# A change to a kernel

A Trainium2 kernel in raw Bass for eight cores. Each change is traced through the code before it is run; then its result is given, and at the end why.

## The inputs

From the reference program:

~~~python
kernel_name = 'mk_prb_d1_jaxref_1024_d97e8e'
~~~

The reference program's inputs, by name, type and shape, before any split over the cores:

~~~text
L0_attn_x: float32 [16, 2048, 1024]
L0_attn_in_proj_w: float32 [2048, 1024]
L0_attn_in_proj_b: float32 [2048]
L0_attn_delta_proj_w: float32 [1024, 1024]
L0_attn_a_log: float32 [1024, 16]
L0_attn_b_proj_w: float32 [128, 1024]
L0_attn_b_proj_b: float32 [128]
L0_attn_c_param: float32 [1024, 16]
L0_attn_conv_w: float32 [1024, 1, 4]
L0_attn_conv_b: float32 [1024]
L0_ffn_w_shared_in: float32 [1024, 2048]
L0_ffn_w_shared_out: float32 [1024, 1024]
L0_ffn_w1_shared: float32 [1024, 2048]
L0_ffn_w2: float32 [8, 1024, 1024]
L0_ffn_w_gate: float32 [1024, 8]
L0_ffn_gate_bias: float32 [8]
~~~

## The kernel

This version passes the check below. Parts that the changes do not touch are left out, as marked.

~~~python
import math
import numpy as np
from contextlib import ExitStack
import concourse.bass as bass
import concourse.mybir as mybir
from concourse.bass_utils import run_bass_kernel_spmd
F32 = mybir.dt.float32
BF16 = mybir.dt.bfloat16
U32 = mybir.dt.uint32
AF = mybir.ActivationFunctionType
ALU = mybir.AluOpType
AX = mybir.AxisListType
NCORES = 8
D = 1024
TC = 512
NCH = 8
NTOK = NCH * TC
NST = 16
KCV = 4
E = 8
NSCAN = 128 * NCH
R_DA = 3
R_DB = 5
R_H = 8
R_REP = 8
R_PC = 5
R_BANK = 4
R_Z = 5
GS = 23
NB = NTOK * 2 // 128 + E - 1
ES = 16
LROWS = E * NTOK // 128 + 8
CADD = 4
DIR = 4
N_HW = 26
DU_DVE = 6
E0 = 688
E_STEP = 8
E_IN = 41
STAGE7 = 128 * 7
Q0 = -160
PE_US = {"v": 2.1, "u": 1.9, "si": 1.9, "hd": 1.9, "dl": 1.9, "cv": 1.2, "ou": 2.9,
         "xt": 0.8, "lt": 0.6, "bp": 1.9, "gt": 0.9, "rk": 1.2, "xe": 0.8, "em": 1.9}
SLOT_US = 1.6
ROOM = [q for q in range(78, 900) if not 74 <= q % 128 < 94]
def tile_room(n):
    return ROOM.index(132) + 61 * (DIR - 1) + 14 * (n - 4 * DIR)
def tile_slot(n):
    return ROOM[tile_room(n)]
def wanted_items():
    w = []
    for c in range(NCH):
        b = 128 * c
        for g in range(8):
            w.append((b + ((2, 13, 27, 43, 60, 75, 95, 105) if c else
                           (8, 14, 22, 46, 58, 66.6, 95, 105))[g], "v", (c, g)))
        for n in range(16):
# ... lines 58 to 94 left out
    w.sort(key=lambda x: x[0])
    return w
def build_plan():
    pe, act, dve, pool, sp = [], [], [], [], []
    done = {}
    a_at, v_at, p_at, du_at = {}, {}, {}, {}
    free_at = []
    now = -1000.0
    def on_act(slot, key):
        a_at[key] = slot
        act.append((slot, key))
        return slot
    def on_dve(slot, key):
        v_at[key] = slot
        dve.append((slot, key))
        return slot
    def on_pool(slot, key):
        p_at[key] = slot
        pool.append((slot, key))
        return slot
# ... lines 115 to 126 left out
    for want, kind, args in wanted_items():
# ... lines 128 to 141 left out
        elif kind in ("bp", "dl", "cv"):
# ... lines 143 to 250 left out
        key = ("z",) + divmod(n, 8)
# ... lines 252 to 270 left out
        t1 = done[("em", e - 2, 1)] + 1 if e >= 2 else t0
        on_pool(t1, ("w2", e))
    t0 = v_at[("g", NCH - 1, 21)] + 1
    for s in range(ES):
        on_dve(t0 + s, ("et", s))
    on_pool(max(t0 + ES + 1, p_at[("sc", NCH - 1, 3, 1)] + 3), ("ent", 0))
    assert p_at[("ent", 0)] + 4 <= E0 - 16, p_at[("ent", 0)]
    sp.append((a_at[("xn", NCH - 1, 3)] + 2, ("econ",)))
    for n in range(32):
        on_pool(140 + 15 * n, ("w2c", n))
    for n in range(32 - N_HW):
        on_pool(14 + 9 * n, ("wc", n))
    for n in range(4):
        on_pool((20, 36, 52, 76)[n], ("w1c", n))
    for n in range(4 * CADD, 4 * NCH):
        sp.append((tile_slot(n) + 7, ("xcp", n)))
    for c in range(DIR, NCH):
        sp.append((max(128 * (c - 1) - 2, a_at[("xt", c, 3)] + 4), ("xr", c)))
    sp.append((100, ("init",)))
    pieces = []
    for slot, key in pe:
        if key[0] == "v":
            pieces.append((key[2], key, key))
        elif key[0] == "si":
            pieces.append((8 + 2 * key[2] + key[3], key, key))
        elif key[0] == "ou" and key[3] == 0:
            for kp in range(4):
                pieces.append((24 + 4 * key[2] + kp, key, ("ou", key[1], key[2], 3)))
    for n, (src, first, final) in enumerate(pieces):
        s = done[pieces[n - R_PC][2]] + 1 if n >= R_PC else -100
        if n < N_HW:
            s = on_act(math.floor(max(s, done[first] - 7)), ("wc", n))
            sp.append((s + 1, ("wb", n)))
            sp.append((a_at[("wc", n - 4)] + 1 if n >= 4 else -107, ("ws", n)))
        else:
            if n < 40:
                s = max(s, done[first] - 11)
            sp.append((s, ("pc", n)))
    for r in range(32 * NCH):
        c, cb = divmod(r, 32)
        s = du_at[(c, cb // 4)] + 4
        if r >= R_REP:
            pc, pcb = divmod(r - R_REP, 32)
            s = max(s, 128 * pc + 16 * (pcb // 4) + 12 + pcb % 4)
        sp.append((s, ("rep", r)))
    for n in range(8 * NCH):
# ... lines 317 to 322 left out
        lst.sort(key=lambda x: x[0])
    return pe, act, dve, pool, sp, pieces
PE_L, ACT_L, DVE_L, POOL_L, SP_L, PIECES = build_plan()
Q1 = max(lst[-1][0] for lst in (PE_L, ACT_L, DVE_L, POOL_L)) + 2
assert min(lst[0][0] for lst in (PE_L, ACT_L, DVE_L, POOL_L)) >= Q0
def by_slot(lst):
    d = {}
    for slot, key in lst:
        d.setdefault(slot, []).append(key)
    return d
PE_AT, ACT_AT, DVE_AT, POOL_AT = (by_slot(x) for x in (PE_L, ACT_L, DVE_L, POOL_L))
TANH = [key for _, key in ACT_L if key[0] in ("ct", "vt", "st", "ht")]
TANH_N = {key: n for n, key in enumerate(TANH)}
PIECE_OF = {}
# ... lines 337 to 341 left out
PC_COUNT = {}
for _n in range(N_HW, len(PIECES)):
    PC_COUNT[_n] = 1 + sum(_m % R_PC == _n % R_PC for _m in range(N_HW, _n))
WC_ORDER = list(dict.fromkeys(_p[0] for _p in PIECES))
assert WC_ORDER[:N_HW] == [_p[0] for _p in PIECES[:N_HW]]
PE_N = {key: n for n, (_, key) in enumerate(PE_L)}
LN_FIRST = [("de", c, 0) for c in range(NCH)]
LN_FINAL = [("dl", c, 7) for c in range(NCH)]
# ... lines 350 to 356 left out
def hd_index(c, i, h):
    return (4 * c + i) * 2 + h
def bank_done(key):
    kind, a = key[0], key[1:]
# ... lines 361 to 387 left out
def tanh_done(key):
    kind, a = key[0], key[1:]
    if kind == "ct":
        return "dv_cv", 8 * a[0] + a[1] + 1
    if kind == "vt":
        return "dv_v", 8 * a[0] + a[1] + 1
    if kind == "st":
        return "dv_s", 8 * a[0] + a[1] + 1
    return "dv_hs", hd_index(*a) + 1
def piece_done(n):
    key = PIECES[n][2]
    a = key[1:]
    if key[0] == "v":
        return "pe_v", 8 * a[0] + a[1] + 1
    if key[0] == "si":
        return "pe_si", 16 * a[0] + 2 * a[1] + a[2] + 1
    return "pe_ou", 8 * a[0] + 4 * a[1] + a[2] + 1
ADD_WAIT, ADD_DONE = {}, {}
N_ADD = [0, 0]
# ... lines 407 to 420 left out
STT_POS = [0] * (NSCAN // 4)
for _n, _i in enumerate(k[1] for _, k in ACT_L if k[0] == "stt"):
    STT_POS[_i] = _n + 1
def ost_done(n):
    if n < 8 * CADD:
        return ("os0", "os1")[n % 2], 16 * (n // 2 + 1)
    return ("ob0", "ob1")[n % 2], 16 * (n // 2 + 1 - 4 * CADD)
def eadd_done(e, hh):
    return ADD_DONE[("eadd", e, hh if e >= E_IN else -1)]
def tile_order(s):
    return s // 2 + (s % 2) * ((NB + 1) // 2)
G_POS = {}
# ... lines 433 to 437 left out
K_ID, K_AL, K_CC, K_CM, K_WC, K_BS, K_TR, K_M = 0, 128, 256, 384, 416, 448, 960, 1088
NSET = 1090
P_BIU, P_BBP, P_GB, P_IO, P_TK, P_RUN, P_NH = 0, 8, 9, 17, 25, 57, 65
NPER = 66
T_LT, T_IB, T_KC, T_P, T_E0, T_O = 0, 64, 64 + NB, 96 + NB, 97 + NB, 105 + NB
NTAB = 106 + NB
# ... lines 444 to 454 left out
    def cols(w):
        k, m = w.shape
        return np.ascontiguousarray(
            w.reshape(8, 128, m // 128, 128).transpose(2, 1, 0, 3).reshape(m // 128, 128, 1024))
# ... lines 459 to 471 left out
    w1 = ww1.reshape(8, 128, 2, 2, 512).transpose(3, 2, 1, 0, 4)
# ... lines 473 to 518 left out
def build():
    nc = bass.Bass("TRN2", target_bir_lowering=False, dynamic_dma_scratch_size=4096)
    def din(name, shape):
        return nc.dram_tensor(name, shape, F32, kind="ExternalInput").ap()
    def dint(name, shape, dt):
        return nc.dram_tensor(name, shape, dt, kind="Internal").ap()
    x_h = din("x", [NTOK, D])
    wu_h, wd_h = din("wu", [8, 128, 1024]), din("wd", [8, 128, 1024])
    wst_h, wbp_h, wgt_h = din("wst", [32, 128, 1024]), din("wbp", [128, 8, 128]), din("wgt", [128, 8, 8])
    w1_h, w2_h = din("w1", [4, 128, 4096]), din("w2", [1024, 8192])
    kset_h, kper_h, ktab_h = din("kset", [128, NSET]), din("kper", [128, NPER]), din("ktab", [128, NTAB])
    lst0_h, zero_h = din("lst0", [LROWS, 128, 2]), din("zero", [128, D])
    out_h = nc.dram_tensor("out", [NTOK + 128, D], F32, kind="ExternalOutput").ap()
    wsb_h = dint("wsb", [32, 128, 1024], BF16)
    w2b_h = dint("w2b", [1024, 8192], BF16)
    dud_h = dint("dud", [2, 1024, 2, TC], BF16)
    bd_h = dint("bd", [2, 128, TC], BF16)
    xs_h = dint("xs", [4 * (NCH - DIR), 128, 1024], BF16)
    hid_h = dint("hid", [NTOK + 128, 512], F32)
    lst_h = dint("lst", [LROWS * 128, 2], F32)
    sem_names = """
    sx0 sx1 s_ks s_kp s_kt s_wu0 s_wu1 s_wd0 s_wd1 s_wbp s_wgt s_w10 s_w11 s_w12 s_w13 s_wc ws0 ws1 ws2 ws3 wb0 wb1 wb2 wb3 wb4 sx2 sx3 s_xs xr0 xr1 s_w2c s_xcp s_pad s_lst
    pc0 pc1 pc2 pc3 pc4 rp0 rp1 rp2 rp3 rp4 rp5 rp6 rp7 br0 br1 s_bst os0 os1 ob0 ob1 s_xa s_dst0 s_dst1 us0 us1
    sc0 sc1 hs0 hs1 s_ent gt0 gt1 wl0 wl1 s_ad0 s_ad1
    s_scan s_exp s_dbu
    pe_y pe_xt pe_u pe_bp pe_gt pe_rk pe_dl pe_cv pe_v pe_si pe_hd pe_ou pe_lt pe_xe pe_em
    ac_set ac_wc ac_wu ac_xn ac_xt ac_u ac_bp ac_ge ac_de ac_dl ac_ct ac_vt ac_st ac_ht ac_stt ac_ou ac_xe ac_em
    dv_set dv_wu dv_bn dv_gl dv_g dv_du dv_cv po_du dv_v dv_z dv_s dv_m dv_hs dv_hm dv_et dv_tk
    po_set po_lx po_ln po_halo
    """.split()
    with ExitStack() as ctx:
        en = ctx.enter_context
        def T(name, shape, dt):
            return en(nc.sbuf_tensor(name, shape, dt))
        win = T("win", [128, 8, 8, 128], BF16)
        wdl = T("wdl", [128, 8, 8, 128], BF16)
        w1 = T("w1s", [128, 4, 8, 512], BF16)
        wbp = T("wbps", [128, 8, 128], BF16)
        wgt = T("wgts", [128, 8, 8], BF16)
        cdiag = T("cdiag", [128, 32, 128], BF16)
        csel = T("csel", [128, 128, 32], BF16)
# ... lines 560 to 572 left out
        smid = T("smid", [128, 8, TC], BF16)
# ... lines 574 to 578 left out
        ring = T("ring", [128, R_PC, 1024], BF16)
# ... lines 580 to 621 left out
        run = kper[:, P_RUN:P_RUN + 8]
        iob = kper[:, P_IO:P_IO + 8]
        pA = en(nc.psum_tensor("pA", [128, R_DA, TC], F32))
        pY = en(nc.psum_tensor("pY", [128, TC], F32))
        pG = en(nc.psum_tensor("pG", [128, R_BANK, TC], F32))
        SEM = {n: en(nc.semaphore(n)) for n in sem_names}
        S = type("SS", (), SEM)
        pcs = [S.pc0, S.pc1, S.pc2, S.pc3, S.pc4]
        rps = [S.rp0, S.rp1, S.rp2, S.rp3, S.rp4, S.rp5, S.rp6, S.rp7]
        brs, uss, scs = [S.br0, S.br1], [S.us0, S.us1], [S.sc0, S.sc1]
        hss, oss, obs, ads = [S.hs0, S.hs1], [S.os0, S.os1], [S.ob0, S.ob1], [S.s_ad0, S.s_ad1]
        gts, wls, sxs = [S.gt0, S.gt1], [S.wl0, S.wl1], [S.sx0, S.sx1]
        wss = [S.ws0, S.ws1, S.ws2, S.ws3]
        wbs = [S.wb0, S.wb1, S.wb2, S.wb3, S.wb4]
        w1f = w1[:, 3].rearrange("p k m -> p (k m)").bitcast(F32)
        stage = [hrow[:].rearrange("p a f -> p (a f)"), ost[:].rearrange("p a f -> p (a f)"),
                 w1f[:, 0:1024], w1f[:, 1024:2048]]
        repf = rep[:, 0:4].rearrange("p r a f -> p (r a f)").bitcast(F32)
        xrs = [S.xr0, S.xr1]
        dsts, w1s = [S.s_dst0, S.s_dst1], [S.s_w10, S.s_w11, S.s_w12, S.s_w13]
        def du_done(n):
            return (S.dv_du, n + 1 - 8 * DU_DVE) if n >= 8 * DU_DVE else (S.po_du, n + 1)
        def tile_of(n):
            return xnT[:, n // 4 % 2, n % 4] if n < 4 * DIR else xf[:]
        def xtok_of(n):
            return repf[:, 1024 * (n - 2):1024 * (n - 1)] if n in (2, 3) else xtok[:, n % 2, :]
        def x_here(n):
            if n in (2, 3):
                return (S.sx2, S.sx3)[n - 2], 16
            return sxs[n % 2], 16 * max(n // 2, 1)
        def off(ap):
            return bass.IndirectOffsetOnAxis(ap=ap, axis=0)
        with nc.Block("prog") as blk:
            @blk.sync
            def _(s):
                s.dma_start(xtok[:, 0, :], x_h[0:128, :]).then_inc(S.sx0, 16)
                s.dma_start(xtok[:, 1, :], x_h[128:256, :]).then_inc(S.sx1, 16)
                s.dma_start(kper[:], kper_h).then_inc(S.s_kp, 16)
                s.dma_start(xtok_of(2), x_h[256:384, :]).then_inc(S.sx2, 16)
                s.dma_start(xtok_of(3), x_h[384:512, :]).then_inc(S.sx3, 16)
                s.dma_start(kset, kset_h).then_inc(S.s_ks, 16)
                for a in range(2):
                    s.dma_start(wuf[:, 4 * a:4 * a + 4, :], wu_h[4 * a:4 * a + 4].rearrange("g p f -> p g f")
                                ).then_inc([S.s_wu0, S.s_wu1][a], 16)
                s.dma_start(lst_h.rearrange("(a b) f -> a (b f)", b=128),
                            lst0_h.rearrange("a b f -> a (b f)")).then_inc(S.s_lst, 16)
                for slot, key in SP_L:
                    kind = key[0]
                    if kind == "x":
                        n = 4 * key[1] + key[2]
                        if n < 4:
                            continue
                        s.wait_ge(S.ac_xn, n - 1)
                        s.dma_start(xtok[:, n % 2, :], x_h[128 * n:128 * (n + 1), :]
                                    ).then_inc(sxs[n % 2], 16)
                    elif kind == "xcp":
                        n = key[1]
                        s.dma_start(out_h[128 * n:128 * (n + 1), :], x_h[128 * n:128 * (n + 1), :]
                                    ).then_inc(S.s_xcp, 16)
                    elif kind == "ws":
                        n = key[1]
                        if n < 4:
                            s.wait_ge(S.dv_wu, 4)
                            s.wait_ge(S.ac_wu, 4)
                        else:
                            s.wait_ge(S.ac_wc, n - 3)
                        s.dma_start(stage[n % 4], wst_h[WC_ORDER[n]]).then_inc(wss[n % 4], 16)
                    elif kind == "wb":
                        n = key[1]
                        s.wait_ge(S.ac_wc, n + 1)
                        s.dma_start(wsb_h[WC_ORDER[n]], ring[:, n % R_PC, :]).then_inc(wbs[n % R_PC], 16)
                    elif kind == "pc":
                        n = key[1]
                        src = PIECES[n][0]
                        nm, val = piece_done(n - R_PC)
                        s.wait_ge(SEM[nm], val)
                        if n - R_PC < N_HW:
                            s.wait_ge(wbs[n % R_PC], 16 * ((n - R_PC) // R_PC + 1))
                        if n < 64:
                            k = WC_ORDER.index(src)
                            if k < N_HW:
                                s.wait_ge(wbs[k % R_PC], 16 * (k // R_PC + 1))
                            else:
                                s.wait_ge(S.s_wc, 16 * (32 - N_HW))
                        s.dma_start(ring[:, n % R_PC, :], wsb_h[src]).then_inc(pcs[n % R_PC], 16)
                    elif kind == "xs":
                        n = key[1]
                        s.wait_ge(S.ac_xt, n + 1)
                        s.dma_start(xs_h[n - 4 * DIR], xf[:].rearrange("p k m -> p (k m)")).then_inc(S.s_xs, 16)
                    elif kind == "xr":
                        c = key[1]
                        s.wait_ge(S.s_xs, 16 * 4 * (c + 1 - DIR))
                        s.wait_ge(S.pe_v, 8 * (c - 1))
                        s.wait_ge(S.pe_si, 16 * (c - 1))
# ... lines 716 to 736 left out
                    elif kind == "dst":
# ... lines 738 to 741 left out
                        s.dma_start(dud_h[c % 2, 512 * hf:512 * (hf + 1), 0, :]
                                    .rearrange("(g p) f -> p g f", p=128),
                                    dlt[:, 4 * hf:4 * hf + 4, :]).then_inc(dsts[hf], 16)
                    elif kind == "ust":
                        c, g = key[1:]
# ... lines 747 to 752 left out
                    elif kind == "init":
                        s.dma_start(hid_h[NTOK:NTOK + 128, :], zero_h[:, 0:512]).then_inc(S.s_pad, 16)
                        s.dma_start(out_h[NTOK:NTOK + 128, :], zero_h).then_inc(S.s_pad, 16)
                    elif kind == "ost":
                        c, hh, i = key[1:]
# ... lines 758 to 768 left out
                    elif kind == "rep":
# ... lines 770 to 779 left out
                        if j == 0:
                            s.wait_ge(dsts[g // 4], 16 * (c + 1))
                            s.wait_ge(uss[(8 * c + g) % 2], 16 * ((8 * c + g) // 2 + 1))
                        src = dud_h[c % 2, 32 * cb:32 * (cb + 1)].rearrange("d a f -> d (a f)")
# ... lines 784 to 786 left out
                    else:
                        s.wait_ge(S.ac_xn, 4 * NCH)
                        s.dma_start(ktab, ktab_h).then_inc(S.s_kt, 16)
                s.wait_ge(S.s_xcp, 64 * (NCH - CADD))
                s.wait_ge(S.s_pad, 32)
                s.wait_ge(S.os0, 64 * CADD)
                s.wait_ge(S.os1, 64 * CADD)
# ... lines 794 to 799 left out
            def _(sc):
                sc.preload_act_table_set("exp_and_others")
                sc.wait_ge(S.s_ks, 16)
                sc.activation(acol[:], kset[:, K_AL:K_AL + 128], AF.Exp).then_inc(S.ac_set, 1)
                sc.wait_ge(S.ac_set, 1)
                sc.mul(acol[:], acol[:], -1.0).then_inc(S.ac_set, 1)
                sc.activation(idb[:], kset[:, K_ID:K_ID + 128], AF.Copy).then_inc(S.ac_set, 1)
                sc.activation(trib[:], kset[:, K_TR:K_TR + 128], AF.Copy).then_inc(S.ac_set, 1)
                sc.activation(idf[:], kset[:, K_ID:K_ID + 128], AF.Copy).then_inc(S.ac_set, 1)
                sc.wait_ge(S.s_kp, 16)
                sc.mul(kper[:, P_BBP:P_BBP + 1], kper[:, P_BBP:P_BBP + 1], 0.5).then_inc(S.ac_set, 1)
                def exp_of(k):
# ... lines 812 to 824 left out
                def bank(key):
                    return pG[:, PE_N[key] % R_BANK, :]
                def tanh_of(key, item, sem):
                    n = TANH_N[key]
                    if n >= 2:
                        nm, val = tanh_done(TANH[n - 2])
                        sc.wait_ge(SEM[nm], val)
                    sc.activation(tt[:, n % 2, :], bank(item), AF.Tanh, scale=0.5).then_inc(sem, 1)
                for q in range(Q0, Q1):
                    if 0 <= q + 2 < NSCAN:
                        exp_of(q + 2)
                    for key in ACT_AT.get(q, []):
                        kind = key[0]
                        c = key[1]
                        if kind == "wc":
                            sc.wait_ge(wss[c % 4], 16 * (c // 4 + 1))
                            if c >= R_PC:
                                nm, val = piece_done(c - R_PC)
                                sc.wait_ge(SEM[nm], val)
                                sc.wait_ge(wbs[c % R_PC], 16 * (c // R_PC))
                            sc.activation(ring[:, c % R_PC, :], stage[c % 4], AF.Copy).then_inc(S.ac_wc, 1)
                        elif kind == "wu":
                            sc.wait_ge([S.s_wu0, S.s_wu1][c // 4], 16)
                            sc.activation(win[:, c].rearrange("p k m -> p (k m)"), wuf[:, c, :], AF.Copy
                                          ).then_inc(S.ac_wu, 1)
                        elif kind == "xn":
                            n = 4 * c + key[2]
                            sc.wait_ge(S.po_ln, 2 * c + key[2] // 2 + 1)
                            if n >= 2:
                                sc.wait_ge(S.pe_xt, n - 1)
                            sc.activation(xn[:, n % 2, :], xtok_of(n), AF.Identity,
                                          bias=rs[:, n % 2, 1:2], scale=rs[:, n % 2, 0:1]
                                          ).then_inc(S.ac_xn, 1)
                        elif kind == "xt":
                            n = 4 * c + key[2]
                            sc.wait_ge(S.pe_xt, n + 1)
                            if n > 4 * DIR:
                                sc.wait_ge(S.pe_hd, 4 * n)
                                sc.wait_ge(S.pe_gt, n)
                                sc.wait_ge(S.s_xs, 16 * (n - 4 * DIR))
                            elif 2 <= c < DIR:
                                sc.wait_ge(S.pe_hd, 16 * (c - 1))
# ... lines 867 to 869 left out
                            sc.activation(tile_of(n),
                                          bank(key).bitcast(BF16).rearrange("p (k t) -> p k t", k=8),
                                          AF.Copy).then_inc(S.ac_xt, 1)
                        elif kind == "u":
                            g = key[2]
                            sc.wait_ge(S.pe_u, 8 * c + g + 1)
                            if g == 0:
                                sc.wait_ge(S.s_kp, 16)
                                sc.wait_ge(S.po_halo, c + 1)
                            sc.activation(u[:, g, 3:3 + TC], bank(key), AF.Identity,
                                          bias=kper[:, P_BIU + g:P_BIU + g + 1]).then_inc(S.ac_u, 1)
# ... lines 881 to 898 left out
                        elif kind == "dl":
# ... lines 900 to 903 left out
                            if c > 0 and g % 4 == 0:
                                sc.wait_ge(dsts[g // 4], 16 * c)
                            sc.activation(dlt[:, g, :], bank(key), AF.Ln, bias=1.0).then_inc(S.ac_dl, 1)
                            if g == 7:
# ... lines 908 to 921 left out
                        elif kind == "ou":
# ... lines 923 to 927 left out
                            else:
                                sc.wait_ge(S.ac_wc, N_HW)
                            sc.activation(ost[:, n % 2, :], bank(key), AF.Copy).then_inc(S.ac_ou, 1)
                        elif kind == "stt":
                            sc.wait_ge(S.s_scan, 4 * c + 4)
# ... lines 933 to 953 left out
            def _(v):
# ... lines 955 to 971 left out
                def bank(key):
                    return pG[:, PE_N[key] % R_BANK, :]
# ... lines 974 to 1138 left out
                for q in range(Q0, Q1):
# ... lines 1140 to 1143 left out
                    for key in DVE_AT.get(q, []):
# ... lines 1145 to 1162 left out
                        if kind == "wu":
                            v.wait_ge([S.s_wu0, S.s_wu1][c // 4], 16)
                            v.tensor_copy(win[:, c].rearrange("p k m -> p (k m)"), wuf[:, c, :]
                                          ).then_inc(S.dv_wu, 1)
                        elif kind == "gl":
                            i = key[2]
                            v.wait_ge(S.pe_gt, 4 * c + i + 1)
                            if c == 0:
                                v.wait_ge(S.s_kp, 16)
                            else:
                                v.wait_ge(S.dv_g, G_POS[(c - 1, 10)])
# ... lines 1174 to 1181 left out
                        elif kind == "bn":
                            n = 4 * c + key[2]
                            v.wait_ge(*x_here(n))
                            if n >= 2:
                                v.wait_ge(S.po_ln, n // 2)
                            v.bn_stats(bst6[:, n % 2, 0:6], xtok_of(n)[:, 0:512]).then_inc(S.dv_bn, 1)
                            v.bn_stats(bst6[:, n % 2, 6:12], xtok_of(n)[:, 512:1024]).then_inc(S.dv_bn, 1)
# ... lines 1189 to 1198 left out
                                                   1.0, bank(key), ALU.add, ALU.mult).then_inc(S.dv_cv, 1)
                        elif kind == "v":
                            n = 8 * c + key[2]
                            v.wait_ge(S.ac_vt, n + 1)
                            if n >= 2:
                                v.wait_ge(S.dv_z, n - 1)
                            v.scalar_tensor_tensor(v_s[:, n % 2, :], tt[:, TANH_N[("vt",) + key[1:]] % 2, :],
                                                   1.0, bank(key), ALU.add, ALU.mult).then_inc(S.dv_v, 1)
                        elif kind == "z":
                            n = 8 * c + key[2]
                            v.wait_ge(S.dv_v, n + 1)
                            v.wait_ge(S.pe_y, 4 * (n + 1))
                            if n >= R_Z:
                                pc, pg = divmod(n - R_Z, 8)
                                v.wait_ge(S.pe_ou, 8 * pc + 4 * (pg // 4) + 4)
                            v.scalar_tensor_tensor(z[:, n % R_Z, :], pY[:], 0.5, v_s[:, n % 2, :],
                                                   ALU.mult, ALU.mult).then_inc(S.dv_z, 1)
                        elif kind == "s":
                            n = 8 * c + key[2]
                            v.wait_ge(S.ac_st, n + 1)
                            if n >= 2:
                                v.wait_ge(S.dv_m, n - 1)
                            v.scalar_tensor_tensor(s_t[:, n % 2, :],
                                                   tt[:, TANH_N[("st",) + key[1:]] % 2, :], 1.0,
                                                   bank(("si", c, key[2], 0)), ALU.add, ALU.mult
                                                   ).then_inc(S.dv_s, 1)
                        elif kind == "m":
                            jj = key[2]
                            v.wait_ge(S.pe_si, 16 * c + 2 * jj + 2)
                            v.wait_ge(S.dv_s, 8 * c + jj + 1)
                            if c > 0 and jj == 0:
                                v.wait_ge(S.pe_ou, 8 * c)
                            v.scalar_tensor_tensor(smid[:, jj, :], s_t[:, jj % 2, :],
                                                   0.5, bank(("si", c, jj, 1)), ALU.mult, ALU.mult
                                                   ).then_inc(S.dv_m, 1)
                        elif kind == "hs":
                            v.wait_ge(S.ac_ht, hd_index(*key[1:]) + 1)
                            if hd_index(*key[1:]) > 0:
                                v.wait_ge(S.dv_hm, hd_index(*key[1:]))
                            v.scalar_tensor_tensor(s_t[:, 2, :],
                                                   tt[:, TANH_N[("ht",) + key[1:]] % 2, :], 1.0,
                                                   bank(("hd",) + key[1:] + (0,)), ALU.add, ALU.mult
                                                   ).then_inc(S.dv_hs, 1)
                        else:
# ... lines 1243 to 1246 left out
                            if n < 2 and hh == 0:
                                v.wait_ge(S.ac_wc, N_HW)
                            if n >= 2 and hh == 0:
                                v.wait_ge(hss[n % 2], 16 * (n // 2))
# ... lines 1251 to 1255 left out
            def _(g):
                g.dma_start(wbp[:], wbp_h).then_inc(S.s_wbp, 16)
                g.dma_start(wgt[:], wgt_h).then_inc(S.s_wgt, 16)
                for a in range(2):
                    g.dma_start(wdl[:, 4 * a:4 * a + 4].rearrange("p g k m -> p g (k m)"),
                                wd_h[4 * a:4 * a + 4].rearrange("g p f -> p g f")
                                ).then_inc([S.s_wd0, S.s_wd1][a], 16)
                w2_rows = g.to_reg(8 * 128 - 1)
                def dbu_of(k):
# ... lines 1265 to 1277 left out
                for q in range(Q0, Q1):
                    if q == -100:
                        g.wait_ge(S.s_ks, 16)
                        g.tensor_tensor(csel[:],
                                        kset[:, K_CM:K_CM + 32].unsqueeze(1).broadcast_to([128, 128, 32]),
                                        kset[:, K_CC:K_CC + 128].unsqueeze(2).broadcast_to([128, 128, 32]),
                                        ALU.mult).then_inc(S.po_set, 1)
                    if 0 <= q + 3 < NSCAN:
                        dbu_of(q + 3)
                    for key in POOL_AT.get(q, []):
                        kind = key[0]
                        c = key[1]
                        if kind == "ln":
                            n = 2 * c + key[2]
                            g.wait_ge(S.dv_bn, 6 * n + 6)
                            g.wait_ge(S.s_kp, 16)
                            if n > 0:
                                g.wait_ge(S.ac_xn, 2 * n)
                            g.tensor_scalar(rs[:, :, 0], mv[:, :, 1], 1e-5, None, ALU.add
                                            ).then_inc(S.po_lx, 1)
                            g.tensor_scalar(rs[:, :, 1], mv[:, :, 0], -1.0, None, ALU.mult
                                            ).then_inc(S.po_lx, 1)
                            g.wait_ge(S.po_lx, 3 * n + 1)
                            g.tensor_tensor(rs[:, :, 0], rs[:, :, 0],
                                            kper[:, P_NH:P_NH + 1].broadcast_to([128, 2]), ALU.pow
                                            ).then_inc(S.po_lx, 1)
                            g.wait_ge(S.po_lx, 3 * n + 3)
                            g.tensor_tensor(rs[:, :, 1], rs[:, :, 1], rs[:, :, 0], ALU.mult
                                            ).then_inc(S.po_ln, 1)
                        elif kind == "halo":
                            if c > 0:
# ... lines 1309 to 1311 left out
                            if c % 4 == 0:
                                g.memset(u[:, :, 0:3], 0.0).then_inc(S.po_halo, 1)
                            else:
                                g.tensor_copy(u[:, :, 0:3], u[:, :, TC:TC + 3]).then_inc(S.po_halo, 1)
                        elif kind == "du":
                            n = 8 * c + key[2]
                            g.wait_ge(S.dv_cv, n + 1)
                            g.wait_ge(S.ac_dl, n + 1)
                            g.tensor_tensor(du[:, n % 2, :], du[:, n % 2, :], dlt[:, key[2], :], ALU.mult
                                            ).then_inc(S.po_du, 1)
                        elif kind == "wc":
                            src = WC_ORDER[N_HW + c]
                            g.dma_start(wsb_h[src], wst_h[src]).then_inc(S.s_wc, 16)
                        elif kind == "w1c":
                            g.wait_ge(S.ac_wu, 4)
                            g.wait_ge(S.dv_wu, 4)
                            if c == 3:
                                g.wait_ge(S.ac_wc, N_HW)
                            g.dma_start(w1[:, c].rearrange("p k m -> p (k m)"), w1_h[c]).then_inc(w1s[c], 16)
                        elif kind == "sc":
                            i, k = key[2:]
                            g.wait_ge(S.dv_g, GS * (c + 1))
                            if c == 0:
                                g.wait_ge(S.s_lst, 16)
                            g.indirect_dma_start(lst_h[:, :], off(pidx[:, c % 2, k, i:i + 1]),
                                                 gw[:, c % 2, k, i, :], None).then_inc(scs[c % 2], 16)
                        elif kind == "xacc":
                            g.wait_ge(S.os0, 64 * (c + 1))
                            g.wait_ge(S.os1, 64 * (c + 1))
                            if c > 0:
                                g.wait_ge(S.s_xa, 16 * c)
                            g.dma_start(out_h[TC * c:TC * (c + 1), :], x_h[TC * c:TC * (c + 1), :],
                                        accum_op=ALU.add, max_dma_last_dim=2048).then_inc(S.s_xa, 16)
                        elif kind == "add":
                            hh, i = key[2:]
                            g.wait_ge(S.ac_ou, 8 * c + 4 * hh + i + 1)
                            g.wait_ge(S.s_xcp, 64 * (NCH - CADD))
                            for nm, val in ADD_WAIT[key]:
                                g.wait_ge(SEM[nm], val)
# ... lines 1351 to 1353 left out
                        elif kind == "w2c":
                            g.dma_start(w2b_h[32 * c:32 * (c + 1), :], w2_h[32 * c:32 * (c + 1), :],
                                        max_dma_last_dim=2048).then_inc(S.s_w2c, 16)
                        elif kind == "ent":
                            g.wait_ge(S.dv_et, ES)
# ... lines 1359 to 1363 left out
                        elif kind == "gth":
                            if c == 0:
                                g.wait_ge(S.hs0, 16 * 2 * NCH)
                                g.wait_ge(S.hs1, 16 * 2 * NCH)
                                g.wait_ge(S.s_pad, 32)
                                g.wait_ge(S.dv_tk, 4)
                            elif c >= 2:
# ... lines 1371 to 1373 left out
                        elif kind == "w2":
                            if c == 0:
                                g.wait_ge(S.pe_hd, 16 * NCH)
                                g.wait_ge(S.s_w2c, 16 * 32)
                            elif c >= 2:
                                g.wait_ge(S.pe_em, 2 * (c - 1))
# ... lines 1380 to 1382 left out
                        else:
                            hh = key[2]
                            g.wait_ge(S.ac_em, 2 * c + abs(hh) + 1)
                            if c == 0:
                                g.wait_ge(S.s_xcp, 64 * (NCH - CADD))
                                g.wait_ge(S.s_xa, 16 * CADD)
                            for nm, val in ADD_WAIT[key]:
# ... lines 1390 to 1400 left out
            def _(t):
                t.wait_ge(S.ac_set, 5)
                def take_bank(key):
                    n = PE_N[key]
                    if n >= R_BANK:
                        nm, val = bank_done(PE_L[n - R_BANK][1])
                        t.wait_ge(SEM[nm], val)
                    return pG[:, n % R_BANK, :]
                def take_pieces(key):
                    for n in PIECE_OF[key]:
                        if n < N_HW:
                            t.wait_ge(S.ac_wc, n + 1)
                        else:
                            t.wait_ge(pcs[n % R_PC], 16 * PC_COUNT[n])
                def y_of(i):
                    c, r = divmod(i, 32)
                    gg, ng = divmod(r, 4)
                    if i == 0:
                        t.wait_ge(S.po_set, 1)
                    if ng == 0 and i > 0:
                        t.wait_ge(S.dv_z, i // 4)
# ... lines 1422 to 1427 left out
                def cols_of(bank, lhs, c):
                    for kc in range(8):
                        ins = t.matmul(bank, lhs[:, 128 * kc:128 * (kc + 1)], xnT[:, c % 2, :, kc, :],
                                       start=(kc == 0), stop=(kc == 7))
                    return ins
                def bias_of(bank, n):
                    r = 32 * (n % 4)
                    return t.matmul(bank, brow[r:r + 2, n // 4, :], ones[r:r + 2, :],
                                    start=False, stop=True, skip_group_check=True)
                for q in range(Q0, Q1):
                    if q >= 4 and q % 4 == 0 and q // 4 <= NSCAN // 4:
                        y_of(q // 4 - 1)
                    for key in PE_AT.get(q, []):
# ... lines 1441 to 1451 left out
                        elif kind == "u":
# ... lines 1453 to 1455 left out
                            else:
                                t.wait_ge(xrs[c % 2], 16 * ((c - DIR) // 2 + 1))
                            t.wait_ge([S.dv_wu, S.ac_wu][g % 2], g // 2 + 1)
                            ins = cols_of(bank, win[:, g].rearrange("p k m -> p (k m)"), c)
                            ins.then_inc(S.pe_u, 1)
                        elif kind == "bp":
                            t.wait_ge(S.ac_u, 8 * c + 8)
                            t.wait_ge(S.s_wbp, 16)
                            for kc in range(8):
                                ins = t.matmul(bank, wbp[:, kc, :], u[:, kc, 3:3 + TC],
                                               start=(kc == 0), stop=(kc == 7))
                            ins.then_inc(S.pe_bp, 1)
                        elif kind == "gt":
                            n = 4 * c + key[2]
                            t.wait_ge(S.ac_xt, n + 1)
                            t.wait_ge(S.s_wgt, 16)
                            for kc in range(8):
                                ins = t.matmul(bank[:, 0:8], tile_of(n)[:, kc, :], wgt[:, kc, :],
                                               start=(kc == 0), stop=(kc == 7))
                            ins.then_inc(S.pe_gt, 1)
                        elif kind == "rk":
                            t.wait_ge(S.dv_g, G_POS[(c, 12)])
                            t.wait_ge(S.dv_set, 6)
                            for i in range(4):
                                t.matmul(bank[:, 8 * i:8 * i + 8], trib[:], ohs[:, 8 * i:8 * i + 8],
# ... lines 1481 to 1488 left out
                        elif kind == "dl":
                            g = key[2]
                            t.wait_ge(S.ac_u, 8 * c + 8)
                            t.wait_ge([S.s_wd0, S.s_wd1][g // 4], 16)
                            for kc in range(8):
                                ins = t.matmul(bank, wdl[:, g, kc, :], u[:, kc, 3:3 + TC],
                                               start=(kc == 0), stop=(kc == 7))
                            ins.then_inc(S.pe_dl, 1)
                        elif kind == "cv":
                            g = key[2]
                            t.wait_ge(S.ac_u, 8 * c + 8)
                            t.wait_ge(S.dv_set, 6)
                            for k in range(KCV):
                                t.matmul(bank, cdiag[:, 4 * g + k, :], u[:, g, k:k + TC],
                                         start=(k == 0), stop=(k == KCV - 1))
                            bias_of(bank, 8 + g).then_inc(S.pe_cv, 1)
                        elif kind == "v":
                            take_pieces(key)
                            cols_of(bank, ring[:, PIECE_OF[key][0] % R_PC, :], c)
                            bias_of(bank, key[2]).then_inc(S.pe_v, 1)
                        elif kind == "si":
                            take_pieces(key)
                            ins = cols_of(bank, ring[:, PIECE_OF[key][0] % R_PC, :], c)
                            ins.then_inc(S.pe_si, 1)
                        elif kind == "hd":
                            i, hh, ab = key[2:]
                            t.wait_ge(w1s[2 * hh + ab], 16)
                            t.wait_ge(S.ac_xt, 4 * c + i + 1)
                            for kc in range(8):
                                ins = t.matmul(bank, tile_of(4 * c + i)[:, kc, :],
                                               w1[:, 2 * hh + ab, kc, :], start=(kc == 0), stop=(kc == 7))
                            ins.then_inc(S.pe_hd, 1)
                        elif kind == "ou":
                            hh, i = key[2:]
                            take_pieces(key)
                            t.wait_ge(S.dv_m, 8 * c + 8)
                            t.wait_ge(S.dv_z, 8 * c + 4 * hh + 4)
                            for kc in range(8):
                                n = PIECE_OF[key][kc // 2]
# ... lines 1528 to 1560 left out
def kernel(**inputs):
    shared = pack_inputs(inputs)
    x = np.ascontiguousarray(np.asarray(inputs["L0_attn_x"], np.float32))
    nc = build()
    in_maps = []
    for cidx in range(NCORES):
        m = dict(shared)
        m["x"] = np.ascontiguousarray(x[2 * cidx:2 * cidx + 2].reshape(NTOK, D))
        in_maps.append(m)
    res = run_bass_kernel_spmd(nc, in_maps, core_ids=list(range(NCORES)))
    return np.concatenate([r["out"][:NTOK].reshape(2, 2048, D) for r in res.results], axis=0)
~~~

## The check

Each version is built for the chip and then run in the instruction-level simulator with its race detector on. The run must end, and the outputs must be finite and agree with the reference within bounds. A version can fail by a data race, a semaphore race, a deadlock, NaN or inf, wrong values, a read of memory that it has not written, or a refusal by the build. The simulator fills memory that was never written with NaN and refuses most reads of bytes that still belong to an earlier tile.

## Change 1, to the kernel above

~~~diff
--- before.py
+++ after.py
@@ -42,6 +42,9 @@
 PE_US = {"v": 2.1, "u": 1.9, "si": 1.9, "hd": 1.9, "dl": 1.9, "cv": 1.2, "ou": 2.9,
          "xt": 0.8, "lt": 0.6, "bp": 1.9, "gt": 0.9, "rk": 1.2, "xe": 0.8, "em": 1.9}
 SLOT_US = 1.6
+STAGE_OF = [k % 3 if k < 21 else k % 2 for k in range(N_HW)]
+STAGE_PREV = [max([j for j in range(k) if STAGE_OF[j] == STAGE_OF[k]], default=-1) for k in range(N_HW)]
+STAGE_NR = [STAGE_OF[:k + 1].count(STAGE_OF[k]) for k in range(N_HW)]
 ROOM = [q for q in range(78, 900) if not 74 <= q % 128 < 94]
 def tile_room(n):
     return ROOM.index(132) + 61 * (DIR - 1) + 14 * (n - 4 * DIR)
@@ -280,8 +283,9 @@
         on_pool(140 + 15 * n, ("w2c", n))
     for n in range(32 - N_HW):
         on_pool(14 + 9 * n, ("wc", n))
-    for n in range(4):
-        on_pool((20, 36, 52, 76)[n], ("w1c", n))
+    for n in range(16):
+        on_pool(-64 + 4 * n, ("w1c", n))
+        sp.append((-107 if n < 2 else -64 + 4 * (n - 2) + 1, ("w1l", n)))
     for n in range(4 * CADD, 4 * NCH):
         sp.append((tile_slot(n) + 7, ("xcp", n)))
     for c in range(DIR, NCH):
@@ -299,9 +303,10 @@
     for n, (src, first, final) in enumerate(pieces):
         s = done[pieces[n - R_PC][2]] + 1 if n >= R_PC else -100
         if n < N_HW:
-            s = on_act(math.floor(max(s, done[first] - 7)), ("wc", n))
+            prev = a_at[("wc", STAGE_PREV[n])] if STAGE_PREV[n] >= 0 else -9
+            s = on_act(math.floor(max(s, done[first] - (7 if src < 24 else 16), prev + 4)), ("wc", n))
+            sp.append((prev + 1, ("ws", n)))
             sp.append((s + 1, ("wb", n)))
-            sp.append((a_at[("wc", n - 4)] + 1 if n >= 4 else -107, ("ws", n)))
         else:
             if n < 40:
                 s = max(s, done[first] - 11)
@@ -537,14 +542,14 @@
     hid_h = dint("hid", [NTOK + 128, 512], F32)
     lst_h = dint("lst", [LROWS * 128, 2], F32)
     sem_names = """
-    sx0 sx1 s_ks s_kp s_kt s_wu0 s_wu1 s_wd0 s_wd1 s_wbp s_wgt s_w10 s_w11 s_w12 s_w13 s_wc ws0 ws1 ws2 ws3 wb0 wb1 wb2 wb3 wb4 sx2 sx3 s_xs xr0 xr1 s_w2c s_xcp s_pad s_lst
+    sx0 sx1 s_ks s_kp s_kt s_wu0 s_wu1 s_wd0 s_wd1 s_wbp s_wgt s_wc ws0 ws1 ws2 wl_0 wl_1 wb0 wb1 wb2 wb3 wb4 sx2 sx3 s_xs xr0 xr1 s_w2c s_xcp s_pad s_lst
     pc0 pc1 pc2 pc3 pc4 rp0 rp1 rp2 rp3 rp4 rp5 rp6 rp7 br0 br1 s_bst os0 os1 ob0 ob1 s_xa s_dst0 s_dst1 us0 us1
     sc0 sc1 hs0 hs1 s_ent gt0 gt1 wl0 wl1 s_ad0 s_ad1
     s_scan s_exp s_dbu
     pe_y pe_xt pe_u pe_bp pe_gt pe_rk pe_dl pe_cv pe_v pe_si pe_hd pe_ou pe_lt pe_xe pe_em
     ac_set ac_wc ac_wu ac_xn ac_xt ac_u ac_bp ac_ge ac_de ac_dl ac_ct ac_vt ac_st ac_ht ac_stt ac_ou ac_xe ac_em
     dv_set dv_wu dv_bn dv_gl dv_g dv_du dv_cv po_du dv_v dv_z dv_s dv_m dv_hs dv_hm dv_et dv_tk
-    po_set po_lx po_ln po_halo
+    po_set po_w1 po_lx po_ln po_halo
     """.split()
     with ExitStack() as ctx:
         en = ctx.enter_context
@@ -631,14 +636,14 @@
         brs, uss, scs = [S.br0, S.br1], [S.us0, S.us1], [S.sc0, S.sc1]
         hss, oss, obs, ads = [S.hs0, S.hs1], [S.os0, S.os1], [S.ob0, S.ob1], [S.s_ad0, S.s_ad1]
         gts, wls, sxs = [S.gt0, S.gt1], [S.wl0, S.wl1], [S.sx0, S.sx1]
-        wss = [S.ws0, S.ws1, S.ws2, S.ws3]
+        wss = [S.ws0, S.ws1, S.ws2]
         wbs = [S.wb0, S.wb1, S.wb2, S.wb3, S.wb4]
-        w1f = w1[:, 3].rearrange("p k m -> p (k m)").bitcast(F32)
         stage = [hrow[:].rearrange("p a f -> p (a f)"), ost[:].rearrange("p a f -> p (a f)"),
-                 w1f[:, 0:1024], w1f[:, 1024:2048]]
+                 z[:, 3:5].rearrange("p a f -> p (a f)")]
+        w1f = smid[:].rearrange("p a f -> p (a f)").bitcast(F32)
         repf = rep[:, 0:4].rearrange("p r a f -> p (r a f)").bitcast(F32)
         xrs = [S.xr0, S.xr1]
-        dsts, w1s = [S.s_dst0, S.s_dst1], [S.s_w10, S.s_w11, S.s_w12, S.s_w13]
+        dsts, w1ls = [S.s_dst0, S.s_dst1], [S.wl_0, S.wl_1]
         def du_done(n):
             return (S.dv_du, n + 1 - 8 * DU_DVE) if n >= 8 * DU_DVE else (S.po_du, n + 1)
         def tile_of(n):
@@ -680,12 +685,18 @@
                                     ).then_inc(S.s_xcp, 16)
                     elif kind == "ws":
                         n = key[1]
-                        if n < 4:
-                            s.wait_ge(S.dv_wu, 4)
-                            s.wait_ge(S.ac_wu, 4)
-                        else:
-                            s.wait_ge(S.ac_wc, n - 3)
-                        s.dma_start(stage[n % 4], wst_h[WC_ORDER[n]]).then_inc(wss[n % 4], 16)
+                        if STAGE_PREV[n] >= 0:
+                            s.wait_ge(S.ac_wc, STAGE_PREV[n] + 1)
+                        elif STAGE_OF[n] == 2:
+                            s.wait_ge(S.dv_set, 6)
+                            s.wait_ge(S.po_set, 1)
+                        s.dma_start(stage[STAGE_OF[n]], wst_h[WC_ORDER[n]]).then_inc(wss[STAGE_OF[n]], 16)
+                    elif kind == "w1l":
+                        n = key[1]
+                        if n >= 2:
+                            s.wait_ge(S.po_w1, n - 1)
+                        s.dma_start(w1f[:, 1024 * (n % 2):1024 * (n % 2 + 1)],
+                                    w1_h[n // 4, :, 1024 * (n % 4):1024 * (n % 4 + 1)]).then_inc(w1ls[n % 2], 16)
                     elif kind == "wb":
                         n = key[1]
                         s.wait_ge(S.ac_wc, n + 1)
@@ -837,12 +848,12 @@
                         kind = key[0]
                         c = key[1]
                         if kind == "wc":
-                            sc.wait_ge(wss[c % 4], 16 * (c // 4 + 1))
+                            sc.wait_ge(wss[STAGE_OF[c]], 16 * STAGE_NR[c])
                             if c >= R_PC:
                                 nm, val = piece_done(c - R_PC)
                                 sc.wait_ge(SEM[nm], val)
                                 sc.wait_ge(wbs[c % R_PC], 16 * (c // R_PC))
-                            sc.activation(ring[:, c % R_PC, :], stage[c % 4], AF.Copy).then_inc(S.ac_wc, 1)
+                            sc.activation(ring[:, c % R_PC, :], stage[STAGE_OF[c]], AF.Copy).then_inc(S.ac_wc, 1)
                         elif kind == "wu":
                             sc.wait_ge([S.s_wu0, S.s_wu1][c // 4], 16)
                             sc.activation(win[:, c].rearrange("p k m -> p (k m)"), wuf[:, c, :], AF.Copy
@@ -1208,6 +1219,8 @@
                             n = 8 * c + key[2]
                             v.wait_ge(S.dv_v, n + 1)
                             v.wait_ge(S.pe_y, 4 * (n + 1))
+                            if n == 3:
+                                v.wait_ge(S.ac_wc, 21)
                             if n >= R_Z:
                                 pc, pg = divmod(n - R_Z, 8)
                                 v.wait_ge(S.pe_ou, 8 * pc + 4 * (pg // 4) + 4)
@@ -1226,6 +1239,8 @@
                             jj = key[2]
                             v.wait_ge(S.pe_si, 16 * c + 2 * jj + 2)
                             v.wait_ge(S.dv_s, 8 * c + jj + 1)
+                            if c == 0 and jj == 0:
+                                v.wait_ge(S.po_w1, 16)
                             if c > 0 and jj == 0:
                                 v.wait_ge(S.pe_ou, 8 * c)
                             v.scalar_tensor_tensor(smid[:, jj, :], s_t[:, jj % 2, :],
@@ -1323,11 +1338,12 @@
                             src = WC_ORDER[N_HW + c]
                             g.dma_start(wsb_h[src], wst_h[src]).then_inc(S.s_wc, 16)
                         elif kind == "w1c":
-                            g.wait_ge(S.ac_wu, 4)
-                            g.wait_ge(S.dv_wu, 4)
-                            if c == 3:
-                                g.wait_ge(S.ac_wc, N_HW)
-                            g.dma_start(w1[:, c].rearrange("p k m -> p (k m)"), w1_h[c]).then_inc(w1s[c], 16)
+                            if c == 0:
+                                g.wait_ge(S.ac_wu, 4)
+                                g.wait_ge(S.dv_wu, 4)
+                            g.wait_ge(w1ls[c % 2], 16 * (c // 2 + 1))
+                            g.tensor_copy(w1[:, c // 4, 2 * (c % 4):2 * (c % 4) + 2, :].rearrange("p k m -> p (k m)"),
+                                          w1f[:, 1024 * (c % 2):1024 * (c % 2 + 1)]).then_inc(S.po_w1, 1)
                         elif kind == "sc":
                             i, k = key[2:]
                             g.wait_ge(S.dv_g, GS * (c + 1))
@@ -1512,7 +1528,7 @@
                             ins.then_inc(S.pe_si, 1)
                         elif kind == "hd":
                             i, hh, ab = key[2:]
-                            t.wait_ge(w1s[2 * hh + ab], 16)
+                            t.wait_ge(S.po_w1, 4 * (2 * hh + ab) + 4)
                             t.wait_ge(S.ac_xt, 4 * c + i + 1)
                             for kc in range(8):
                                 ins = t.matmul(bank, tile_of(4 * c + i)[:, kc, :],
~~~

### Trace

1. Hunks, in order.
- Constants: `STAGE_OF`, `STAGE_PREV`, `STAGE_NR` for the 26 staged pieces; three slots up to k=20, two after.
- Plan: `w1c` becomes 16 Pool slots from -64 in steps of 4; 16 `w1l` SP items are added; `wc` gets a `prev + 4` bound and a 16-slot lead for `src >= 24`; `ws` moves to `prev + 1`.
- Semaphores: `s_w10..13` and `ws3` go; `wl_0`, `wl_1`, `po_w1` come.
- Buffers: stage 2 is now `z[:, 3:5]`; stage 3 goes; `w1f` is `smid` viewed as F32.
- SP: `ws` waits are rewritten and `w1l` is added. ACT `wc` uses the new indices.
- DVE: z at `n == 3` waits `ac_wc` 21; the first m waits `po_w1` 16.
- Pool: `w1c` is a `tensor_copy`, no longer a casting DMA. PE: `hd` waits `po_w1`.

2. Slot sequence by hand. k=0,1,2 take slots 0,1,2, and so on to k=20 in slot 2. k=21 has 21%2=1, k=22 slot 0, k=23 slot 1, k=24 slot 0, k=25 slot 1. `STAGE_PREV[21]`: slot 1 was last used by k=19. `STAGE_PREV[22]`: slot 0 was last used by k=18. `STAGE_NR[20]`=7, `STAGE_NR[21]`=8, `STAGE_NR[25]`=10. For k=21, SP waits `ac_wc` 20, so piece 19 has been consumed; ACT then waits `wss[1]` 128, the eighth load. One load per slot semaphore is in flight, since each reload follows the ACT read, which itself waited on the full earlier count.

3. Does each stage operand hold 1024 F32? `hrow` and `ost` served unchanged before. `z[:, 3:5]` flattens to 2 x 512 = 1024 elements, without a bitcast, while `smid` (BF16) gets one. The allocation of `z` is left out. If it were BF16, the SP load from F32 `wst_h` would cast, which the Trainium skill's DMA page allows only from GpSimd. Printed evidence on the dtype: `PE_US["ou"]` is 2.9 against 1.9 for the eight-matmul `si`. `ou` has eight contraction chunks taken from four pieces of two (`kc // 2`), equal to the eight `smid` chunks, and waits for only four z groups per half. That fits z being added by four transposing products with the separate F32 identity `idf`, beside the BF16 `idb`. An F32 z is therefore consistent with the cost table, and the slice is 4096 bytes. The printed lines do not establish a cast.

4. Who else touches `z[:, 3:5]`? The z writer uses `n % 5`, so slots 3 and 4 are first written at n=3 and n=4. Stage 2's last use is k=20. `if n == 3: v.wait_ge(S.ac_wc, 21)` makes 21 completed conversions precede it; n=4 follows on the same in-order engine. z readers: `ou` needs `dv_z` 4 at least, after the write at n=3. The first load into the slot waits `dv_set` 6 and `po_set` 1, covering setup readers on DVE and Pool. Does an ACT setup read of `kset` remain uncovered? `kset`'s place is left out. If it sat at z's start in F32, 1090 words end below word 1536 where slot 3 begins; no overlap can be shown.

5. Can the z wait close a loop? z 3 waits for wc 20; wc 20 waits `piece_done(15)`. PE's later `y_of` waits `dv_z`: i=16 waits for `dv_z` 4, at q=68. Whether piece 15 stands before that depends on `wanted_items`, left out. Counting the printed v wants for c=0 (8, 14, 22, 46, 58, 66.6, 95, 105) and 16 si pieces, the plan places wc 20 no earlier than piece 15's done slot. z 3's own slot is hidden, so this cannot be followed to a cycle.

6. `w1` conversion, first trips. SP at -107 issues w1l 0 and 1 into `smid` halves 0 and 1. Pool at -64 waits `ac_wu` 4 and `dv_wu` 4, then `wl_0` 16, copies, `po_w1`=1. w1l 2 waits `po_w1` 1 and overwrites half 0. Middle, n=9: it waits `po_w1` 8, meaning copy 7 has finished reading half 1; Pool c=9 waits `wl_1` 16*5=80, the fifth odd load. Last, n=15: it waits 14; c=15 waits 128, the eighth. No two loads share a semaphore in flight.

7. Shapes. `w1_h[n // 4, :, 1024*(n % 4):...]` is [128,1024]; `w1[:, c // 4, 2*(c % 4):+2, :]` is 2 x 512 = 1024. Chunk order k then m matches the earlier full-row DMA. F32 to BF16 on GpSimd, SBUF to SBUF, touches no PSUM. `hd` for index 2hh+ab waits 4, 8, 12, 16: exactly the copies of that quarter.

8. `smid` handover. The first m writes `smid` after `po_w1` 16, when all copies are complete; later m's follow on DVE. PE reads `smid` only after `dv_m`. Before the loads, does anything own `smid`? No printed earlier writer appears.

9. Removed waits. `ws` lost the wu waits because its stages no longer lie in `w1`. `w1c` keeps them at c=0, covering the old `wuf` region; in-order issue behind that sequencer wait carries them to c=1..15. The old `c == 3` wait on `ac_wc` guarded stages in `w1`, now gone. `hrow` and `ost` reuse still waits `ac_wc` N_HW in `hs` and `ou`.

10. Early Pool blocking. Could w1c 0 at -64 wait on wu, while ACT reaches wu only after an xn needing a later Pool `ln`? The wu and ln slots are left out; no cycle follows. SP: w1l n sits at 4n-71, before w1c n at 4n-64, and after w1c n-2 at 4n-72. The three form an increasing chain.

11. Order of `wc` on ACT. `ac_wc` counts need index order. The 16-slot lead could place an ou piece ahead of its predecessor, but it is also held by `done[pieces[n - R_PC][2]] + 1` and `prev + 4`. The values of `done` are hidden, so an inversion is not shown. The `wb` items follow each wc by `s + 1`, with the ring waits untouched.

12. Weighing. No fault follows from the printed lines. Riskiest is the load into `z[:, 3:5]`, closed by `v.wait_ge(S.ac_wc, 21)`; the residual doubts are z's dtype and the hidden slots of wu, ln and the ou pieces. The forecast is that the version passes.

Verdict before the run: it passes the check (chance of passing: 70 in 100).

### Result

The version passed the check. It also gave the right result on a Trainium2 chip.

## Why change 1 passed

A near version deadlocked:

~~~text
DeadlockException: Deadlock detected!
simulate(): machine quiescent with 5 timeline(s) still parked — deadlock:
  Core 0: ACT waits for SP, SP waits for ACT.
  Core 0: ACT is stuck at I-2741 (EventSemaphore, just before kernel.py:855): ws0 (Sem112) is 128 and must be >= 144. SP I-311 (DMACopy, kernel.py:692) would add 16, but comes 3 instructions after I-308, where SP is stuck.
  Core 0: SP is stuck at I-308 (EventSemaphore, just before kernel.py:702): ac_wc (Sem186) is 24 and must be >= 25. ACT I-2744 (Activation, kernel.py:855) would add 1, but comes 3 instructions after I-2741, where ACT is stuck; 1 more instruction would add to it.
[cut]
~~~

From that version to this one:

~~~diff
--- before.py
+++ after.py
@@ -304,7 +304,8 @@
         s = done[pieces[n - R_PC][2]] + 1 if n >= R_PC else -100
         if n < N_HW:
-            s = on_act(math.floor(max(s, done[first] - 7)), ("wc", n))
+            prev = a_at[("wc", STAGE_PREV[n])] if STAGE_PREV[n] >= 0 else -9
+            s = on_act(math.floor(max(s, done[first] - (7 if src < 24 else 16), prev + 4)), ("wc", n))
+            sp.append((prev + 1, ("ws", n)))
             sp.append((s + 1, ("wb", n)))
-            sp.append((a_at[("wc", STAGE_PREV[n])] + 1 if STAGE_PREV[n] >= 0 else -6, ("ws", n)))
         else:
             if n < 40:
~~~

The place most likely to break is the order of loads and write-backs on SP. SP issues its list in order and stops at a wait. `("ws", n)` refills a stage slot that ACT needs for `("wc", n)`. `("wb", n)` waits `ac_wc` n + 1, which only that conversion supplies. So ws n must precede wb n; this rule comes from the code.

This version fixes the order by `prev + 4` in the `max`: wc n stands at least four slots after its slot's previous conversion, so ws at `prev + 1` sorts before wb at `s + 1`. It also appends ws first.

The near version lacked the bound and appended wb first. Its message has ACT needing `ws0` at 144, the ninth load of slot 0. The uses of slot 0 are 0, 3, 6, 9, 12, 15, 18, 22, 24, so this is k = 24. SP stands at `ac_wc` 25, the wait of wb 24, three instructions ahead of the load that would raise `ws0`. `ac_wc` 24 shows wc 0 to 23 done. As ACT reached wc 24 after wc 22, yet wb 24 precedes ws 24, the two conversions likely shared one plan slot, and the tie kept append order. Likely cause of the tie: the four pieces of one `ou` share `done[first]`.

The simulator and a chip run both gave the right result.

The trace in hindsight. The forecast was right, but the trace never compared ws n with wb n on SP, the order that decided the near version. Step 11 came closest: it quotes `prev + 4` and says wb follows wc by `s + 1`, but uses them for ACT order only. Step 9 is false in "still waits `ac_wc` N_HW in `hs` and `ou`": the printed `hs` branch has no such wait; `v.wait_ge(S.ac_wc, N_HW)` stands in the DVE's final `else` branch. Step 3 guessed z's dtype from a cost table. Steps 4, 5, 10 and 11 rested on left-out lines. The pass settles the feared loops in 5 and 10, and that the load into `z[:, 3:5]` is accepted.

To carry over. When a plan sorts loads and write-backs of reused staging slots into one in-order queue, check for each piece, ties included, that its load sorts before the write-back that waits on its conversion.
